# A change to a kernel

A Trainium2 kernel in raw Bass. Each change is traced through the code before it is run; then its result is given, and at the end why.

## The inputs

From the reference program:

~~~python
kernel_name = 'mk_xattn_seq_d4_seqx_r8_4c3444'
~~~

The reference program's inputs, by name, type and shape:

~~~text
x: float32 [8, 128, 256]
ctx_2048: float32 [8, 128, 256]
mask_BxS2_ik0: int32 [8, 128]
mask_BxS2_bf1: bool [8, 128]
mask_Bx1x2048_bf1: bool [8, 1, 256]
L0_xattn_Wqkv0: float32 [3072, 128]
L0_xattn_Wqkv1: float32 [3072, 128]
L0_xattn_Winj0: float32 [3072, 128]
L0_xattn_Winj1: float32 [3072, 128]
L0_xattn_Wo: float32 [128, 1024]
L0_xattn_bo: float32 [128]
L0_xattn_r_w_bias: float32 [16, 64]
L1_xattn_q_w: float32 [256, 256]
L1_xattn_q_b: float32 [256]
L1_xattn_kv_w: float32 [256, 512]
L1_xattn_kv_b: float32 [512]
L1_xattn_out_w: float32 [256, 256]
L1_xattn_out_b: float32 [256]
L1_xattn_postnorm_w: float32 [256]
L1_xattn_mlp_w1: float32 [256, 1024]
L1_xattn_mlp_b1: float32 [1024]
L1_xattn_mlp_w2: float32 [1024, 256]
L1_xattn_mlp_b2: float32 [256]
L2_xattn_ln1_w: float32 [256]
L2_xattn_ln1_b: float32 [256]
L2_xattn_q_w: float32 [256, 256]
L2_xattn_q_b: float32 [256]
L2_xattn_k_w: float32 [256, 256]
L2_xattn_k_b: float32 [256]
L2_xattn_v_w: float32 [256, 256]
L2_xattn_v_b: float32 [256]
L2_xattn_cproj_w: float32 [256, 256]
L2_xattn_cproj_b: float32 [256]
L2_xattn_ln2_w: float32 [256]
L2_xattn_ln2_b: float32 [256]
L2_xattn_fc_w: float32 [256, 1024]
L2_xattn_fc_b: float32 [1024]
L2_xattn_proj_w: float32 [1024, 256]
L2_xattn_proj_b: float32 [256]
L3_xattn_Wq: float32 [128, 128]
L3_xattn_bq: float32 [128]
L3_xattn_Wk: float32 [128, 128]
L3_xattn_bk: float32 [128]
L3_xattn_Wv: float32 [128, 128]
L3_xattn_bv: float32 [128]
~~~

## The kernel

This version passes the check below. Parts that the changes do not touch are left out, as marked.

~~~python
from contextlib import ExitStack
import concourse.bass as bass
from concourse import mybir
from concourse.alu_op_type import AluOpType as ALU
F32 = mybir.dt.float32
BF16 = mybir.dt.bfloat16
I32 = mybir.dt.int32
U8 = mybir.dt.uint8
ACT = mybir.ActivationFunctionType
AX_X = mybir.AxisListType.X
P = 128
B = 8
D = 256
NH = 16
HG = 4
NG = NH // HG
# ... lines 17 to 19 left out
GELU_A = 0.044715
# ... lines 21 to 26 left out
for _name, _n in (("vb1", D), ("ob1", D), ("pw", D), ("b2", D), ("ln1w", D), ("ln1b", D), ("vb2", D),
                  ("cb", D), ("ln2w", D), ("ln2b", D), ("pb", D), ("bv", P)):
    ROWS[_name] = (sum(n for _, n in ROWS.values()), _n)
NROWS = sum(n for _, n in ROWS.values())
# ... lines 31 to 55 stand in the diff
    with ExitStack() as stack:
        def sb(name, shape, dt=F32):
            return stack.enter_context(nc.sbuf_tensor(name, shape, dt))
        def ps(name):
            return stack.enter_context(nc.psum_tensor(name, [P, 512], F32))
        def sem(name):
            return stack.enter_context(nc.semaphore(name))
        MX = [ps(f"MX{i}") for i in range(2)]
        SC = [ps(f"SC{i}") for i in range(2)]
        PV = [ps(f"PV{i}") for i in range(2)]
        GP = [ps(f"GP{i}") for i in range(2)]
        W0 = sb("W0", [P, 6, 4, 512])
        WO = sb("WO", [P, 8, P])
        W1QK = sb("W1QK", [P, 2, 2, D])
        W1V = sb("W1V", [P, 2, D])
        W1O = sb("W1O", [P, NG, D])
        W2QKV = sb("W2QKV", [P, 3, 2, D])
        W2O = sb("W2O", [P, NG, D])
        WA = sb("WA", [P, 2, 1024])
# ... lines 75 to 78 left out
        ident = sb("ident", [P, P])
        identb = sb("identb", [P, P], BF16)
        hmask = sb("hmask", [P, 8 + 16])
# ... lines 82 to 86 left out
        A0 = work[:, 0:8 * D].rearrange("p (c l) -> p c l", l=D)
        Q12 = work[:, 0:NH * P].rearrange("p (h l) -> p h l", l=P)
        Q3 = work[:].rearrange("p (h l) -> p h l", l=D)
        X, T, G = (work[:, 1024 * i:1024 * i + 1024] for i in range(3))
# ... lines 91 to 94 left out
        hT = sb("hT", [P, 2, D])
        Q0 = sb("Q0", [P, NH, D])
        K0 = sb("K0", [P, 8, D])
        K0b = sb("K0b", [P, 2, 2, D], BF16)
        Qb = sb("Qb", [P, 2, HG, D], BF16)
        V0 = sb("V0", [P, 2, 1024])
# ... lines 101 to 105 left out
        U3 = sb("U3", [P, NG, D])
        x0, lat, junk, rec = (U3[:, i, :] for i in range(4))
        K1 = sb("K1", [P, 2, D])
        K1b = sb("K1b", [P, 2, D], BF16)
        V1 = sb("V1", [P, 2, NH, 32])
        K2 = sb("K2", [P, 2, P])
        K2b = sb("K2b", [P, 2, P], BF16)
        V2 = sb("V2", [P, NH, 32])
        K3 = sb("K3", [P, D])
        K3b = sb("K3b", [P, D], BF16)
        V3 = V1
        den = rec[:, 0:P]
        Ax = sb("Ax", [P, NG, P])
# ... lines 119 to 121 left out
        xa = sb("xa", [P, D])
        xb = sb("xb", [P, D])
        oT = sb("oT", [P, 2, P])
        x1 = sb("x1", [P, D])
# ... lines 126 to 136 left out
        b2row = sb("b2row", [P, P], BF16)
        b3row = sb("b3row", [P, D], BF16)
# ... lines 139 to 144 left out
        scratch = nc.dram_tensor("scratch", [P, NG, D], F32, kind="Internal").ap()
        def col(name, i=0):
            return cols[:, COLS[name][0] + i:COLS[name][0] + i + 1]
        def colrange(name, a, b):
            return cols[:, COLS[name][0] + a:COLS[name][0] + b]
        def row(name):
            return rows[:, ROWS[name][0]:ROWS[name][0] + ROWS[name][1]]
        ld_w0 = [sem(f"ld_w0_{i}") for i in range(6)]
        ld_proj, ld_par, ld_rows, ld_wo, ld_w1, ld_w2, ld_w3, ld_mlp, ld_ctx, ld_res, ld_msk, ld_c3, st_u3, st_out = (
            sem(n) for n in ("ld_proj", "ld_par", "ld_rows", "ld_wo", "ld_w1", "ld_w2", "ld_w3", "ld_mlp", "ld_ctx",
                             "ld_res", "ld_msk", "ld_c3", "st_u3", "st_out"))
        const_p, const_v = sem("const_p"), sem("const_v")
        mx_full = [sem(f"mx_full{i}") for i in range(2)]
        gp_full = [sem(f"gp_full{i}") for i in range(2)]
# ... lines 159 to 168 stand in the diff
        (s_msk, s_xm, s_nst, s_ninv, s_xn, s_v, s_std, s_o3) = (
            sem("s_" + n) for n in ("msk", "xm", "nst", "ninv", "xn", "v", "std", "o3"))
        v_step, p_step, f_step, v_apart, p_apart = (
            sem(n) for n in ("v_step", "p_step", "f_step", "v_apart", "p_apart"))
# ... lines 173 to 176 left out
        class Order:
# ... lines 178 to 182 left out
            def bank_taken(self, name):
# ... lines 184 to 186 left out
                if n < 0:
                    name, k = (PROJ[n], 0) if is_first(self.b) else (BODY[n], self.b - 1)
                else:
                    name = self.names[n]
# ... lines 191 to 197 stand in the diff
            return Order(LAST if is_last(b) else BODY, b * (len(BODY) // 2) + len(PROJ) // 2, b)
        prologue = Order(PROJ, 0, None)
        def mx_bank_taken(b, n):
            L, g, u = MX_UNITS[n - 2]
            k = b - 1 if n < 2 else b
            if u == "T":
                return nmT_ready, 16 * k + 4 * L + g + 1
# ... lines 205 to 213 stand in the diff
            eng.wait_ge(s, value)
        class Apart:
            def __init__(self, eng, scratch, s, per_batch):
                self.eng, self.scratch, self.s, self.per_batch = eng, scratch, s, per_batch
            def begin(self, b):
                self.b, self.n = b, 0
            def wait(self, *waits):
                for s, v in waits:
                    wait(self.eng, s, v)
                wait(self.eng, self.s, self.b * self.per_batch + self.n)
                self.eng.tensor_tensor(self.scratch, half[:], half[:], ALU.add).then_inc(self.s, 1)
                self.n += 1
            def end(self):
                assert self.n == self.per_batch, self.n
        class Chain:
            def __init__(self, eng, s, per_batch):
                self.eng, self.s, self.per_batch = eng, s, per_batch
            def begin(self, b):
                self.b, self.n = b, 0
            def step(self, instruction, apart=None):
                instruction.then_inc(self.s, 1)
                self.n += 1
                if apart is not None:
                    apart.wait((self.s, self.b * self.per_batch + self.n))
                else:
                    self.eng.wait_ge(self.s, self.b * self.per_batch + self.n)
# ... lines 240 to 246 left out
        def order_of_maxima(L):
            steps = STEPS[L]
            before = [[] for _ in range(NG * steps + 1)]
            for _, g, u in (unit for unit in MX_UNITS if unit[0] == L):
                at = g * steps - 1 if u == "T" else g * steps + u - steps - 1
                before[max(at, -1)].append((g, u))
            return before
# ... lines 254 to 268 left out
        def _(sp):
# ... lines 270 to 292 left out
            def body(b):
                wait(sp, s_V3, b)
                sp.dma_start(hT[:, :, 0:P], ctxT_in[b]).then_inc(ld_ctx, 16)
                sp.dma_start(uC[:], ctx_in[b]).then_inc(ld_ctx, 16)
                wait(sp, s_x0, b)
                sp.dma_start(zR[:], z_in[b]).then_inc(ld_res, 16)
                wait(sp, s_msk, N_MSK * b)
                sp.dma_start(m1row[0:1, :], mask1[b]).then_inc(ld_msk, 16)
                sp.dma_start(m1col[:], mask1[b].rearrange("o p -> p o")).then_inc(ld_msk, 16)
                sp.dma_start(m2row[0:1, :], mask2[b]).then_inc(ld_msk, 16)
                sp.dma_start(m2col[:], mask2[b].rearrange("o p -> p o")).then_inc(ld_msk, 16)
                sp.dma_start(m3row[:], mask3[b].to_broadcast([P, D])).then_inc(ld_msk, 16)
                for c in range(2):
# ... lines 306 to 312 stand in the diff
                    store_batch(b - 1)
                sp.wait_ge(s_x1, b + 1)
                load_mlp(w2a, w2b)
                if not is_last(b):
                    sp.wait_ge(s_x3, b + 1)
                    load_mlp(w1a, w1b)
                sp.wait_ge(s_U3, 2 * b + 2)
                sp.dma_start(scratch, U3[:]).then_inc(st_u3, 16)
                sp.wait_ge(st_u3, 16 * b + 16)
                for q in range(3):
                    for g in range(NG):
                        src = scratch.rearrange("(s r) g i -> g s r i", r=32)[g][:, 8 * q:8 * q + 8, :]
                        sp.dma_start(C3[32 * g:32 * g + 32, q, :], src).then_inc(ld_c3, 16)
            every_batch(sp, body)
            store_batch(B - 1)
            sp.wait_ge(st_out, 16 * B)
        @block.tensor
        def _(pe):
# ... lines 331 to 337 stand in the diff
                if name[0] in "qk":
                    for c in range(2):
                        piece, at = divmod((2 * i + c + (8 if name[0] == "k" else 0)) * P, 512)
                        pe.wait_ge(ld_w0[piece], 16)
                        for s in range(2):
                            dst = GP[bank][:, c * D + s * P:c * D + s * P + P]
                            pe.matmul(dst, W0[:, piece, 2 * s, at:at + P], zP[:, s * P:s * P + P],
                                      start=True, stop=False)
                            mm = pe.matmul(dst, W0[:, piece, 2 * s + 1, at:at + P], uP[:, s * P:s * P + P],
                                           start=False, stop=True)
                else:
# ... lines 349 to 351 left out
                    mm = pe.matmul(GP[bank][:], uP[:, s * P:s * P + P], W0[:, 4 + w, 2 * s + 1, :],
                                   start=False, stop=True)
                mm.then_inc(gp_full[bank], 1)
            def maxima_pass(b, L, Kb, mrow, ready):
# ... lines 356 to 364 left out
                def maxima(g, u):
                    n = MX_UNITS.index((L, g, u))
                    dst = MX[n % 2]
                    wait(pe, *mx_bank_taken(b, n))
                    if mrow is not None:
                        keys = mrow.shape[1]
                        pe.matmul(dst[:].rearrange("p (a k) -> p a k", k=keys), sel[:, HG, :],
                                  mrow.unsqueeze(1).to_broadcast([P, 512 // keys, keys]), start=True, stop=False,
                                  skip_group_check=True)
                    if L in (0, 3):
                        parts = [(HG * g + u, s) for s in range(2)]
                    else:
                        per = HG // steps
                        parts = [(HG * g + per * u + j, 0) for j in range(per)]
                    w = 512 // len(parts)
                    for j, (h, s) in enumerate(parts):
                        mm = pe.matmul(dst[:, j * w:j * w + w], Qb[:, g % 2, h % HG, s * P:s * P + P], Kb(h),
                                       start=mrow is None, stop=True, skip_group_check=True)
                    mm.then_inc(mx_full[n % 2], 1)
                def shift_rows(g):
                    n = MX_UNITS.index((L, g, "T"))
                    rows_out = MX[n % 2][:].bitcast(BF16)
                    wait(pe, *mx_bank_taken(b, n))
                    pe.wait_ge(nm_ready, 16 * b + 4 * L + g + 1)
                    for s in range(halves):
                        mm = pe.transpose(rows_out[0:8, s * P:s * P + P], nm[:, g % 2, s, :], identb[:])
                    mm.then_inc(mx_full[n % 2], 1)
                def make(g, u):
                    if u == "T":
                        shift_rows(g)
                    else:
                        if u == 0:
# ... lines 397 to 403 stand in the diff
                    heads, kc, w = unit_heads(L, g, u)
                    wait(pe, p_ready, SC_N * b + n - 1)
                    if u == 0:
                        pe.wait_ge(nmT_ready, 16 * b + 4 * L + g + 1)
                    for j, h in enumerate(heads):
                        dst = SC[n % 2][:, j * w:j * w + w]
                        pe.matmul(dst, sel[:, h % HG, :], nmT[:, g % 2, 0:w], start=True, stop=False,
                                  skip_group_check=True)
                        mm = pe.matmul(dst, K(h)[:, kc * P:kc * P + P], Qf(h), start=False, stop=True,
                                       skip_group_check=True)
                    mm.then_inc(sc_full, 1)
                def pv(g, u):
                    n = SC_BASE[L] + g * steps + u
                    heads, kc, w = unit_heads(L, g, u)
# ... lines 418 to 422 left out
                    for j, h in enumerate(heads):
                        if L == 0:
                            dst, v = PV[m % 2][64 * j:64 * j + 64, 0:D], V[:, kc, h * 64:h * 64 + 64]
                        else:
                            s = 32 * (h % HG)
                            dst, v = PV[m % 2][s:s + 32, at:at + w], V(h, kc)
                        mm = pe.matmul(dst, v, Pr[:, n % 4, j * w:j * w + w], start=(kc == 0),
                                       stop=(kc == 1 or L == 2), skip_group_check=True)
                    mm.then_inc(pv_done, 1)
                def denominator(c):
                    pe.wait_ge(ps_ready, 8 * b + c + 1)
                    for j in range(2):
                        mm = pe.matmul(PV[c % 2][64 * j:64 * j + 64, D:2 * D], ones[:],
                                       Psum[:, c % 2, j * D:j * D + D], start=True, stop=True,
                                       skip_group_check=True)
                    mm.then_inc(den_done, 1)
                def out_chunk(c):
                    bank, n = o.at("wo")
                    if c == 0:
                        pe.wait_ge(*o.bank_taken("wo"))
                        pe.wait_ge(ld_wo, 16)
                    pe.wait_ge(s_A0, 8 * b + c + 1)
                    mm = pe.matmul(GP[bank][:, 0:D], WO[:, c, :], A0[:, c, :], start=(c == 0), stop=(c == 7),
                                   skip_group_check=True)
# ... lines 447 to 459 stand in the diff
                        beside(n)
                    if L == 0 and n % 2 and n >= 3:
# ... lines 462 to 472 left out
            def maxima0(b):
                return maxima_pass(b, 0, lambda h: K0b[:, h // HG % 2, h // 2 % 2, :], None, [])
            def body(b):
                o = order_of(b)
                def fill(*names):
                    if not is_last(b):
                        for name in names:
                            project(name, o, b + 1)
                def begin(name, *ready):
                    bank, n = o.at(name)
                    pe.wait_ge(*o.bank_taken(name))
                    for s, v in ready:
                        pe.wait_ge(s, v)
                    return GP[bank], gp_full[bank]
                def transpose_pair(name, src, ready):
                    g, full = begin(name, ready)
                    for c in range(2):
                        mm = pe.transpose(g[:, c * P:c * P + P], src[:, c * P:c * P + P], ident[:])
                    mm.then_inc(full, 1)
                def heads_T(name, W, rhs, width, *ready):
                    g, full = begin(name, *ready)
                    for m in range(2):
                        for c in range(2):
                            mm = pe.matmul(g[:, m * width:m * width + width], W[:, c, m * P:m * P + P], rhs(c),
                                           start=(c == 0), stop=(c == 1), skip_group_check=True)
                    mm.then_inc(full, 1)
                def slots_out(name, W, which):
                    g, full = begin(name)
                    for s in range(NG):
                        pe.wait_ge(s_Ax, 8 * b + 4 * which + s + 1)
                        mm = pe.matmul(g[:, 0:D], Ax[:, s, :], W[:, s, :], start=(s == 0), stop=(s == NG - 1))
                    mm.then_inc(full, 1)
                def mlp_in(name, *ready):
                    g, full = begin(name, *ready)
                    for j in range(4):
                        f = 4 * int(name[1]) + j
                        for c in range(2):
                            mm = pe.matmul(g[:, j * P:j * P + P], WA[:, c, f * P:f * P + P], oT[:, c, :],
                                           start=(c == 0), stop=(c == 1), skip_group_check=True)
                    mm.then_inc(full, 1)
                def mlp_out(name, which):
                    g, full = begin(name)
                    for f in range(8):
                        if f % 4 == 0:
# ... lines 517 to 588 stand in the diff
            for name in PROJ:
                project(name, prologue, 0)
            for unit in early_maxima(None):
                maxima0(0)(*unit)
            every_batch(pe, body)
        @block.scalar
        def _(act):
            def take(o, name):
                bank, n = o.at(name)
                act.wait_ge(gp_full[bank], n + 1)
                return GP[bank]
# ... lines 600 to 614 left out
            def cast(b, L, g):
                j = 4 * L + g - 2
                k, j = (b - 1, j + 16) if j < 0 else (b, j)
                wait(act, mx_done, SC_N * k + SC_BASE[j // 4] + (j % 4 + 1) * STEPS[j // 4])
                dst = Qb[:, g % 2]
                if L == 0:
                    act.wait_ge(s_K0, 4 * b + g + 1)
                    act.activation(K0b[:, g % 2], K0[:, 2 * g:2 * g + 2, :], ACT.Copy)
# ... lines 623 to 637 stand in the diff
                    n += SC_BASE[L]
                    act.wait_ge(sc_full, SC_N * b + n + 1)
                    wait(act, pv_done, SC_N * b + n - 3)
                    if 4 <= n < 20:
                        act.wait_ge(ps_ready, 8 * b + (n - 4) // 2 + 1)
                    bias = {0: 0.0, 1: bcol[:, kc:kc + 1], 2: bcol[:, 2:3], 3: bcol[:, 3 + kc:4 + kc]}[L]
                    act.activation(Pr[:, n % 4, :], SC[n % 2][:], ACT.Exp, bias=bias, scale=scale)\
# ... lines 645 to 652 stand in the diff
                for n in range(NG * steps):
                    for g, u in order_of_maxima(L)[n]:
                        if u == "T":
                            shift_rows(b, L, g)
                    exp(n)
                    if (n + lead) % steps == 0 and 2 <= (n + lead) // steps < NG:
                        cast(b, L, (n + lead) // steps)
                    if after:
                        after(n)
            def std3(b):
                act.wait_ge(s_v, b + 1)
                wait(act, st_out, 16 * b)
                act.activation(C3[:, 3, :], C3[:, 1, :], ACT.Sqrt).then_inc(s_std, 1)
            def mlp(b, which, between):
# ... lines 667 to 673 stand in the diff
                    act.wait_ge(s_T, 4 * b + 2 * which + i + 1)
                    act.activation(T[:, h], T[:, h], ACT.Tanh, scale=GELU_C).then_inc(s_th, 1)
            def body(b):
                o = order_of(b)
                def fill(*names):
                    if not is_last(b):
                        for name in names:
                            project(name, o)
# ... lines 682 to 719 stand in the diff
                    act.activation(U3[:, 2 * i:2 * i + 2, :].rearrange("p g i -> p (g i)"), PV[(PV_BASE[3] + i) % 2][:],
                                   ACT.Copy).then_inc(s_U3, 1)
                def after(n):
# ... lines 723 to 742 left out
        def _(dve):
# ... lines 744 to 746 left out
            def take(o, name):
                bank, n = o.at(name)
                dve.wait_ge(gp_full[bank], n + 1)
                return GP[bank]
# ... lines 751 to 759 left out
            def maxima(b, L, g, u):
# ... lines 761 to 766 left out
                if halves == 2:
                    dst, a = mx[:, g % 2, :, u], 2
                else:
                    a = HG // steps
                    dst = mx[:, g % 2, 0, a * u:a * u + a]
                dve.tensor_reduce(dst, MX[n % 2][:].rearrange("p (a k) -> p a k", a=a), AX_X, ALU.max,
                                  negate=True).then_inc(mx_done, 1)
                if u == steps - 1:
                    m, hi, lo = mx[:, g % 2, 0:halves], nm[:, g % 2, 0:halves, 0:4], nm[:, g % 2, 0:halves, 4:8]
                    dve.wait_ge(mx_done, SC_N * b + SC_BASE[L] + (g + 1) * steps)
# ... lines 777 to 786 stand in the diff
                    if after_step:
                        after_step(n)
            def quotient0(b, c):
                dve.wait_ge(den_done, 8 * b + c + 1)
                wait(dve, s_Ax, 8 * b) if c == 0 else dve.wait_ge(s_A0, 8 * b + c)
                chain.step(dve.reciprocal(rec, PV[c % 2][:, D:2 * D]))
                dve.tensor_tensor(A0[:, c, :], PV[c % 2][:, 0:D], rec, ALU.mult).then_inc(s_A0, 1)
            def quotient(b, L, g):
                bank = PV[(PV_BASE[L] + g) % 2][:, 0:P]
                used = NG * (L - 1) + g
                apart.wait((s_Ax, 8 * b + used) if used else (s_A0, 8 * b + 8),
                           (pv_done, SC_N * b + SC_BASE[L] + (g + 1) * STEPS[L]))
                chain.step(dve.stream_shuffle(den, bank, [16 + r % 16 for r in range(32)]))
                chain.step(dve.reciprocal(den, den))
# ... lines 801 to 810 stand in the diff
                at = HG * (i % 3)
                if i == 3:
                    dve.wait_ge(sc_full, SC_N * b + SC_BASE[3] + 4)
                dve.scalar_tensor_tensor(
                    out=Q3[:, at:at + HG, :], in0=g[:, 0:D].unsqueeze(1).to_broadcast([P, HG, D]),
                    scalar=col("bq"), in1=hmask[:, 8 + HG * i:8 + HG * i + HG].unsqueeze(2).to_broadcast([P, HG, D]),
                    op0=ALU.add, op1=ALU.mult).then_inc(s_Qx, 1)
            def mlp(b, o, names, bias, which):
                for i, name in enumerate(names):
                    g = take(o, name)
                    h = slice(512 * i, 512 * i + 512)
                    dve.tensor_tensor(X[:, h].rearrange("p (f k) -> p f k", k=P),
                                      g[:].rearrange("p (f k) -> p f k", k=P),
                                      colrange(bias, 4 * i, 4 * i + 4).unsqueeze(2).to_broadcast([P, 4, P]),
                                      ALU.add).then_inc(s_X, 1)
# ... lines 826 to 843 stand in the diff
                dve.tensor_tensor(xb[:], xb[:], row(bias), ALU.add).then_inc(s_xb, 1)
            def end3(b):
                ending.begin(b)
                dve.wait_ge(ld_c3, 16 * 3 * NG * (b + 1))
                ending.step(dve.reciprocal(C3[:, 2, :], C3[:, 2, :]))
                ending.step(dve.tensor_tensor(C3[:, 0, :], C3[:, 0, :], C3[:, 2, :], ALU.mult))
# ... lines 850 to 860 left out
            def body(b):
# ... lines 862 to 864 left out
                def fill(*names):
                    if not is_last(b):
                        for name in names:
                            project(name, o)
                def steps0(n):
                    if n == 4:
                        wait(dve, st_u3, 16 * b)
# ... lines 872 to 875 left out
                def v1(name, kc):
                    g = take(o, name)
                    dve.tensor_tensor(V1[:, kc, :, 0:16], g[:, 0:D].rearrange("p (h d) -> p h d", d=16),
                                      row("vb1").rearrange("p (h d) -> p h d", d=16), ALU.add).then_inc(s_V1, 1)
# ... lines 880 to 891 stand in the diff
                for c in range(2):
                    ins = dve.bn_aggr(stat0[:, 12 + 2 * c:14 + 2 * c], stat0[:, 6 * c:6 * c + 6])
                chain.step(ins)
                dve.tensor_scalar(stat0[:, 16:18], stat0[:, 13:16:2], 1e-5, None, ALU.add).then_inc(s_var0, 1)
                dve.wait_ge(s_pow0, b + 1)
                for c in range(2):
# ... lines 898 to 914 stand in the diff
                dve.wait_ge(s_res1, 2 * b + 1)
# ... lines 916 to 921 stand in the diff
                                         op1=ALU.mult).then_inc(s_xb, 1)
                mlp(b, o, ("m0", "m1"), "b1", 0)
                g = take(o, "w2")
# ... lines 925 to 935 stand in the diff
                g = take(o, "o2")
# ... lines 937 to 960 stand in the diff
                apart.end()
            dve.memset(Q0[:], 0.0)
            dve.memset(nmT[:], 0.0)
            dve.memset(V1[:], 1.0)
            dve.memset(V2[:], 1.0)
# ... lines 966 to 1038 left out
    ident = np.eye(P, dtype=np.float32)
    p = np.arange(P)
    hmask = np.concatenate([p[:, None] // 16 == np.arange(8)[None], p[:, None] // 8 == np.arange(16)[None]], axis=1)
# ... lines 1042 to 1070 left out
    ident, hmask, sel = launch_constants(np)
# ... lines 1072 to 1096 left out
~~~

## The check

Each version is built for the chip and then run in the instruction-level simulator with its race detector on. The run must end, and the outputs must be finite and agree with the reference within bounds. A version can fail by a data race, a semaphore race, a deadlock, NaN or inf, wrong values, a read of memory that it has not written, or a refusal by the build. The simulator fills memory that was never written with NaN and refuses most reads of bytes that still belong to an earlier tile.

## Change 1, to the kernel above

~~~diff
--- before.py
+++ after.py
@@ -31,25 +31,25 @@
 STEPS = {0: 4, 1: 2, 2: 1, 3: 4}
 SC_BASE = {0: 0, 1: 16, 2: 24, 3: 28}
 SC_N = 44
-PV_BASE = {0: 0, 1: 8, 2: 12, 3: 16}
-PV_N = 18
+PV_BASE = {0: 0, 1: 10, 2: 14, 3: 18}
+PV_N = 20
 MX_UNITS = [(L, g, u) for L in range(4) for g in range(NG) for u in [*range(STEPS[L]), "T"]]
 MX_N = len(MX_UNITS)
 N_MSK = 7
-V_STEPS = 8 + 2 + 8 * 2 + 4 + 8
+V_STEPS = 8 + 2 + 8 * 2 + 8
 P_STEPS = 7
 F_STEPS = 7
 PROJ = [f"qp{i}" for i in range(4)] + [f"kp{i}" for i in range(4)] + [f"vp{i}" for i in range(4)]
-BODY = ["wo", PROJ[0], "x0T", "v1c", PROJ[1], PROJ[2], "q1", "k1", "v1", PROJ[3], "lat", "o1", PROJ[4], PROJ[5],
-        "oT", "m0", "m1", "k2", PROJ[6], "w2", PROJ[7], PROJ[8], "yT", "q2", "v2", PROJ[9],
-        "o2", PROJ[10], "yT2", "n0", "n1", "k3", "v3", "w4", "q3", PROJ[11]]
+BODY = ["wo", "kp0", "kp1", "kp2", "q1", "k1", "v1", "v1c", "qp0", "o1", "qp1", "oT", "vp0", "m0", "m1", "k2",
+        "vp1", "w2", "qp2", "v2", "yT", "vp2", "q2", "kp3", "o2", "k3", "yT2", "v3", "n0", "n1", "vp3", "w4",
+        "q3", "qp3"]
 LAST = [u for u in BODY if u not in PROJ]
-TAKEN = {"wo": ("x0", 1, 1), "x0T": ("hT", 1, 1), "lat": ("lat", 1, 1),
-         "q1": ("Qx", 8, 2), "k1": ("K1", 1, 1), "v1c": ("V1", 2, 1), "v1": ("V1", 2, 2), "o1": ("xa", 2, 1), "oT": ("oT", 3, 1),
+TAKEN = {"wo": ("x0", 1, 1),
+         "q1": ("Qx", 12, 4), "k1": ("K1", 1, 1), "v1": ("V1", 2, 1), "v1c": ("V1", 2, 2), "o1": ("xa", 2, 1), "oT": ("oT", 3, 1),
          "m0": ("X", 4, 1), "m1": ("X", 4, 2), "k2": ("K2", 1, 1), "w2": ("x1", 1, 1), "yT": ("oT", 3, 2),
-         "q2": ("Qx", 8, 4), "v2": ("V2", 1, 1), "o2": ("xa", 2, 2), "k3": ("K3", 1, 1),
+         "q2": ("Qx", 12, 8), "v2": ("V2", 1, 1), "o2": ("xa", 2, 2), "k3": ("K3", 1, 1),
          "yT2": ("oT", 3, 3), "n0": ("X", 4, 3), "n1": ("X", 4, 4), "v3": ("v3", 1, 1), "w4": ("x3", 1, 1),
-         "q3": ("Qx", 8, 8)}
+         "q3": ("Qx", 12, 12)}
 TAKEN.update({u: ({"q": "Q0", "k": "K0", "v": "V0"}[u[0]], 4, int(u[-1]) + 1) for u in PROJ})
 def build(nc, z_in, ctxT_in, ctx_in, mask1, mask2, mask3, w0, wo, w1qk, w1v, w1o, w1a, w1b,
           w2qkv, w2o, w2a, w2b, w3, cols_in, rows_in, ident_in, hmask_in, sel_in, out):
@@ -159,10 +159,10 @@
         sc_full, pv_done, den_done = sem("sc_full"), sem("pv_done"), sem("den_done")
         mx_done, s_hi, nm_ready, nmT_ready, p_ready, ps_ready = (
             sem(n) for n in ("mx_done", "s_hi", "nm_ready", "nmT_ready", "p_ready", "ps_ready"))
-        (s_Q0, s_Qb, s_K0, s_V0, s_A0, s_x0, s_var0, s_pow0, s_lat, s_hT, s_Qx, s_K1, s_V1, s_K2,
-         s_V2, s_K3, s_v3, s_V3, s_Ax, s_U3) = (sem("s_" + n) for n in (
-             "Q0", "Qb", "K0", "V0", "A0", "x0", "var0", "pow0", "lat", "hT", "Qx", "K1", "V1", "K2",
-             "V2", "K3", "v3", "V3", "Ax", "U3"))
+        (s_Q0, s_Qb, s_K0, s_V0, s_A0, s_x0, s_x0T, s_var0, s_pow0, s_latT, s_lat, s_hT, s_Qx, s_K1, s_K1b, s_V1, s_K2,
+         s_K2b, s_V2, s_K3, s_K3b, s_v3, s_V3, s_Ax, s_U3) = (sem("s_" + n) for n in (
+             "Q0", "Qb", "K0", "V0", "A0", "x0", "x0T", "var0", "pow0", "latT", "lat", "hT", "Qx", "K1", "K1b", "V1", "K2",
+             "K2b", "V2", "K3", "K3b", "v3", "V3", "Ax", "U3"))
         (s_res1, s_res2, s_xa, s_ssq, s_var, s_pow, s_xb, s_oT, s_X, s_sq, s_T, s_th, s_G, s_x1, s_x3) = (
             sem("s_" + n) for n in ("res1", "res2", "xa", "ssq", "var", "pow", "xb", "oT", "X", "sq", "T", "th",
                                     "G", "x1", "x3"))
@@ -191,7 +191,7 @@
                     k = (0 if self.b is None else self.b + 1) if name in PROJ else self.b
                 tile, per_batch, count = TAKEN[name]
                 return by_tile[tile], per_batch * k + count
-        by_tile = {"x0": s_x0, "lat": s_lat, "hT": s_hT, "Qx": s_Qx, "K1": s_K1, "V1": s_V1,
+        by_tile = {"x0": s_x0,  "Qx": s_Qx, "K1": s_K1, "V1": s_V1,
                    "xa": s_xa, "oT": s_oT, "X": s_X, "K2": s_K2, "x1": s_x1, "V2": s_V2, "K3": s_K3,
                    "v3": s_v3, "x3": s_x3, "Q0": s_Q0, "K0": s_K0, "V0": s_V0}
         def order_of(b):
@@ -205,9 +205,13 @@
             return mx_done, SC_N * k + SC_BASE[L] + g * STEPS[L] + u + 1
         def pv_bank_taken(b, m):
             k, m = (b - 1, m + PV_N - 2) if m < 2 else (b, m - 2)
+            if m < 8:
+                return s_A0, 8 * k + m + 1
             if m < PV_BASE[1]:
-                return s_A0, 8 * k + m + 1
-            return (s_Ax, 8 * k + m - 7) if m < PV_BASE[3] else (s_U3, 2 * k + m - 15)
+                return (s_hT, k + 1) if m == 8 else (s_lat, k + 1)
+            if m < PV_BASE[3]:
+                return s_Ax, 8 * k + m - PV_BASE[1] + 1
+            return s_U3, 2 * k + m - PV_BASE[3] + 1
         def wait(eng, s, value):
             if isinstance(value, int) and value <= 0:
                 return
@@ -306,7 +310,8 @@
                     sp.dma_start(m3col[:, c:c + 1], mask3[b][:, c * P:c * P + P].rearrange("o p -> p o"))\
                         .then_inc(ld_msk, 16)
                 if not is_last(b):
-                    sp.wait_ge(s_V0, 4 * b + 4)
+                    for s in (s_Q0, s_K0, s_V0):
+                        sp.wait_ge(s, 4 * b + 4)
                     sp.dma_start(zP[:], z_in[b + 1]).then_inc(ld_proj, 16)
                     sp.dma_start(uP[:], ctx_in[b + 1]).then_inc(ld_proj, 16)
                 if not is_first(b):
@@ -331,7 +336,7 @@
             def project(name, o, k):
                 bank, n = o.at(name)
                 i = int(name[-1])
-                if name == PROJ[0]:
+                if name in ("qp0", "kp0"):
                     pe.wait_ge(ld_proj, 32 * k + 32)
                 if n >= 1 if isinstance(n, int) else True:
                     pe.wait_ge(*o.bank_taken(name))
@@ -397,7 +402,7 @@
                             ready_group(g)
                         maxima(g, u)
                 return make
-            def attention(b, o, L, make, K, Qf, V, between=None, beside=None):
+            def attention(b, o, L, make, K, Qf, V, v_ready, between=None, beside=None, amid=None):
                 steps = STEPS[L]
                 def scores(g, u):
                     n = SC_BASE[L] + g * steps + u
@@ -447,13 +452,17 @@
                     if c == 7:
                         mm.then_inc(gp_full[bank], 1)
                 if L != 0:
-                    for unit in order_of_maxima(L)[-1]:
-                        make(*unit)
+                    for g, u in order_of_maxima(L)[-1]:
+                        if (g, u) == (0, "T") and amid:
+                            amid()
+                        make(g, u)
                 units = [(g, u) for g in range(NG) for u in range(steps)]
                 for n, (g, u) in enumerate(units):
                     for unit in order_of_maxima(L)[n]:
                         make(*unit)
                     scores(g, u)
+                    if n == 2:
+                        pe.wait_ge(*v_ready)
                     if n >= 2:
                         pv(*units[n - 2])
                     if beside:
@@ -517,72 +526,78 @@
                             pe.wait_ge(s_G, 4 * b + 2 * which + f // 4 + 1)
                         mm = pe.matmul(g[:, 0:D], G[:, f * P:f * P + P], WB[:, f, :], start=(f == 0), stop=(f == 7))
                     mm.then_inc(full, 1)
-                pe.wait_ge(s_V0, 4 * b + 4)
-                attention(b, o, 0, maxima0(b), lambda h: K0[:, h // 2, :], lambda h: Q0[:, h, :], V0,
-                          lambda: fill(PROJ[0]))
-                transpose_pair("x0T", x0, (s_x0, b + 1))
-                def v1(name, kc, *ready):
-                    g, full = begin(name, *ready)
+                attention(b, o, 0, maxima0(b), lambda h: K0[:, h // 2, :], lambda h: Q0[:, h, :], V0, (s_V0, 4 * b + 4),
+                          lambda: fill("kp0"))
+                wait(pe, *pv_bank_taken(b, 8))
+                pe.wait_ge(s_x0, b + 1)
+                for c in range(2):
+                    mm = pe.transpose(PV[0][:, c * P:c * P + P], x0[:, c * P:c * P + P], ident[:])
+                mm.then_inc(s_x0T, 1)
+                fill("kp1", "kp2")
+                heads_T("q1", W1QK[:, 0], lambda c: hT[:, c, P:D], P, (s_hT, b + 1), (ld_w1, 48))
+                heads_T("k1", W1QK[:, 1], lambda c: hT[:, c, :], D, (ld_ctx, 32 * b + 32))
+                def v1(name, kc):
+                    g, full = begin(name)
                     for c in range(2):
                         mm = pe.matmul(g[:, 0:D], hT[:, c, kc * P:kc * P + P], W1V[:, c, :],
                                        start=(c == 0), stop=(c == 1))
                     mm.then_inc(full, 1)
-                v1("v1c", 0, (ld_ctx, 32 * b + 32), (ld_w1, 48))
-                fill(PROJ[1], PROJ[2])
-                heads_T("q1", W1QK[:, 0], lambda c: hT[:, c, P:D], P, (s_hT, b + 1), (ld_w1, 48))
-                heads_T("k1", W1QK[:, 1], lambda c: hT[:, c, :], D, (ld_ctx, 32 * b + 32))
                 v1("v1", 1)
-                fill(PROJ[3])
-                g, full = begin("lat")
-                for c in range(2):
-                    mm = pe.transpose(g[:, c * P:c * P + P], hT[:, c, P:D], ident[:])
-                mm.then_inc(full, 1)
+                def amid1():
+                    wait(pe, *pv_bank_taken(b, 9))
+                    for c in range(2):
+                        mm = pe.transpose(PV[1][:, c * P:c * P + P], hT[:, c, P:D], ident[:])
+                    mm.then_inc(s_latT, 1)
+                    v1("v1c", 0)
+                    fill("qp0")
                 make = maxima_pass(b, 1, lambda h: K1b[:, h // 8, :], b1row[:],
-                                   [(s_K1, b + 1), (s_V1, 2 * b + 2), (s_msk, N_MSK * b + N_MSK - 1)])
+                                   [(s_K1b, b + 1), (s_msk, N_MSK * b + N_MSK - 1)])
                 attention(b, o, 1, make, lambda h: K1[:, h // 8, :], lambda h: Q12[:, h, :],
-                          lambda h, kc: V1[:, kc, h, :])
+                          lambda h, kc: V1[:, kc, h, :], (s_V1, 2 * b + 2), amid=amid1)
                 slots_out("o1", W1O, 0)
-                fill(PROJ[4], PROJ[5])
+                fill("qp1")
                 transpose_pair("oT", xb, (s_xb, 3 * b + 1))
+                fill("vp0")
                 mlp_in("m0", (s_oT, 3 * b + 1), (ld_mlp, 64 * b + 32))
                 mlp_in("m1")
                 heads_T("k2", W2QKV[:, 1], lambda c: hT[:, c, 0:P], P, (ld_w2, 32))
-                fill(PROJ[6])
+                fill("vp1")
                 mlp_out("w2", 0)
-                fill(PROJ[7], PROJ[8])
-                transpose_pair("yT", xb, (s_xb, 3 * b + 2))
-                heads_T("q2", W2QKV[:, 0], lambda c: oT[:, c, :], P, (s_oT, 3 * b + 2))
+                fill("qp2")
                 g, full = begin("v2")
                 for c in range(2):
                     mm = pe.matmul(g[:, 0:D], hT[:, c, 0:P], W2QKV[:, 2, c, :], start=(c == 0), stop=(c == 1))
                 mm.then_inc(full, 1)
-                fill(PROJ[9])
-                make = maxima_pass(b, 2, lambda h: K2b[:, h // 8, :], b2row[:], [(s_K2, b + 1), (s_V2, b + 1)])
-                attention(b, o, 2, make, lambda h: K2[:, h // 8, :], lambda h: Q12[:, h, :], lambda h, kc: V2[:, h, :])
+                transpose_pair("yT", xb, (s_xb, 3 * b + 2))
+                fill("vp2")
+                heads_T("q2", W2QKV[:, 0], lambda c: oT[:, c, :], P, (s_oT, 3 * b + 2))
+                fill("kp3")
+                make = maxima_pass(b, 2, lambda h: K2b[:, h // 8, :], b2row[:], [(s_K2b, b + 1)])
+                attention(b, o, 2, make, lambda h: K2[:, h // 8, :], lambda h: Q12[:, h, :],
+                          lambda h, kc: V2[:, h, :], (s_V2, b + 1))
                 slots_out("o2", W2O, 1)
-                fill(PROJ[10])
-                transpose_pair("yT2", xb, (s_xb, 3 * b + 3))
-                mlp_in("n0", (s_oT, 3 * b + 3), (ld_mlp, 64 * b + 64))
-                mlp_in("n1")
                 g, full = begin("k3", (ld_w3, 16))
                 pe.matmul(g[:, 0:D], W3[:, 1, :], uC[:], start=True, stop=True).then_inc(full, 1)
+                transpose_pair("yT2", xb, (s_xb, 3 * b + 3))
                 g, full = begin("v3")
                 for kc in range(2):
                     mm = pe.matmul(g[:, kc * P:kc * P + P], uC[:, kc * P:kc * P + P], W3[:, 2, :],
                                    start=True, stop=True, skip_group_check=True)
                 mm.then_inc(full, 1)
+                mlp_in("n0", (s_oT, 3 * b + 3), (ld_mlp, 64 * b + 64))
+                mlp_in("n1")
+                fill("vp3")
                 mlp_out("w4", 1)
                 g, full = begin("q3", (s_x3, b + 1))
                 pe.matmul(g[:, 0:D], W3[:, 0, :], x3[:], start=True, stop=True).then_inc(full, 1)
-                fill(PROJ[11])
-                make = maxima_pass(b, 3, lambda h: K3b[:], b3row[:], [(s_K3, b + 1), (s_V3, b + 1)])
+                make = maxima_pass(b, 3, lambda h: K3b[:], b3row[:], [(s_K3b, b + 1)])
                 make0 = None if is_last(b) else maxima0(b + 1)
                 def beside(n):
                     if make0:
                         for unit in early_maxima(n):
                             make0(*unit)
                 attention(b, o, 3, make, lambda h: K3[:], lambda h: Q3[:, h % 12, :], lambda h, kc: V3[:, kc, h, :],
-                          beside=beside)
+                          (s_V3, b + 1), beside=beside, amid=lambda: fill("qp3"))
             pe.wait_ge(const_v, 1)
             pe.wait_ge(const_p, 1)
             pe.wait_ge(ld_par, 64)
@@ -623,15 +638,15 @@
                     act.wait_ge(s_Q0, 4 * b + g + 1)
                     src = Q0[:, HG * g:HG * g + HG, :]
                 elif L == 3:
-                    act.wait_ge(s_Qx, 8 * b + 5 + g)
+                    act.wait_ge(s_Qx, 12 * b + 9 + g)
                     src = Q3[:, HG * (g % 3):HG * (g % 3) + HG, :]
                 else:
-                    act.wait_ge(s_Qx, 8 * b + 2 * (L - 1) + g // 2 + 1)
+                    act.wait_ge(s_Qx, 12 * b + 4 * (L - 1) + g + 1)
                     dst, src = Qb[:, g % 2, :, 0:P], Q12[:, HG * g:HG * g + HG, :]
                 act.activation(dst, src, ACT.Copy).then_inc(s_Qb, 1)
             def early(b):
                 return [lambda: cast(b, 0, 0), lambda: cast(b, 0, 1), lambda: shift_rows(b, 0, 0)]
-            def attention(b, L, scale, after=None):
+            def attention(b, L, scale, after=None, amid=None, filling=None):
                 steps = STEPS[L]
                 def exp(n):
                     kc = unit_heads(L, *divmod(n, steps))[1]
@@ -645,8 +660,12 @@
                         .then_inc(p_ready, 1)
                 if L != 0:
                     cast(b, L, 0)
+                    if amid:
+                        amid()
                     cast(b, L, 1)
                     shift_rows(b, L, 0)
+                    if filling:
+                        filling()
                 lead = steps + 2 if steps == 1 else steps + 3
                 if steps < lead - steps:
                     cast(b, L, 2)
@@ -667,7 +686,7 @@
                 for i in range(2):
                     h = slice(512 * i, 512 * i + 512)
                     act.wait_ge(s_X, 4 * b + 2 * which + i + 1)
-                    act.activation(T[:, h], X[:, h], ACT.Square).then_inc(s_sq, 1)
+                    act.activation(T[:, h], X[:, h], ACT.Square, scale=GELU_A ** 0.5).then_inc(s_sq, 1)
                 between()
                 for i in range(2):
                     h = slice(512 * i, 512 * i + 512)
@@ -682,38 +701,39 @@
                 def turned(name, dst, s):
                     g = take(o, name)
                     act.activation(dst, g[:, 0:D].rearrange("p (c k) -> p c k", c=2), ACT.Copy).then_inc(s, 1)
-                def keys(name, K, Kb, bias, width, s):
+                def keys(name, K, Kb, bias, width, s, sb):
                     g = take(o, name)
-                    n = width and len(bias)
-                    for m in range(n):
-                        for dst in (K, Kb):
-                            ins = act.activation(dst(m), g[:, m * width:m * width + width], ACT.Identity, bias=bias[m])
+                    for m in range(len(bias)):
+                        ins = act.activation(K[:, m, :], g[:, m * width:m * width + width], ACT.Identity,
+                                             bias=bias[m])
                     ins.then_inc(s, 1)
+                    act.wait_ge(s, b + 1)
+                    act.activation(Kb, K, ACT.Copy).then_inc(sb, 1)
                 attention(b, 0, 0.125)
                 if not is_first(b):
                     std3(b - 1)
-                keys("k1", lambda m: K1[:, m, :], lambda m: K1b[:, m, :], [col("kb1", 0), col("kb1", 1)], D, s_K1)
-                g = take(o, "lat")
-                act.activation(lat, g[:, 0:D], ACT.Copy).then_inc(s_lat, 1)
-                attention(b, 1, 1.0 / 16)
+                fill("kp0", "kp1", "kp2")
+                def latents():
+                    act.wait_ge(s_latT, b + 1)
+                    act.activation(lat, PV[1][:, 0:D], ACT.Copy).then_inc(s_lat, 1)
+                attention(b, 1, 1.0 / 16, amid=lambda: keys("k1", K1[:], K1b[:], [col("kb1", 0), col("kb1", 1)], D,
+                                                            s_K1, s_K1b), filling=latents)
                 act.wait_ge(s_xa, 2 * b + 1)
                 act.activation(junk, xa[:], ACT.Square, accum_out=stat[:, 0:1]).then_inc(s_ssq, 1)
-                fill(PROJ[4], PROJ[5])
                 turned("oT", oT[:], s_oT)
-                mlp(b, 0, lambda: keys("k2", lambda m: K2[:, m, :], lambda m: K2b[:, m, :],
-                                       [col("kb2", 0), col("kb2", 1)], P, s_K2))
-                fill(PROJ[6], PROJ[7], PROJ[8])
+                fill("vp0")
+                mlp(b, 0, lambda: keys("k2", K2[:], K2b[:], [col("kb2", 0), col("kb2", 1)], P, s_K2, s_K2b))
+                fill("vp1")
                 turned("yT", oT[:], s_oT)
-                fill(PROJ[9])
-                attention(b, 2, 0.25)
-                fill(PROJ[10])
+                fill("vp2")
+                attention(b, 2, 0.25, filling=lambda: fill("kp3"))
                 turned("yT2", oT[:], s_oT)
                 def squares():
                     act.wait_ge(s_v3, b + 1)
                     act.activation(V3[:, :, :, 8:16], V3[:, :, :, 0:8], ACT.Square).then_inc(s_V3, 1)
-                mlp(b, 1, lambda: keys("k3", lambda m: K3[:], lambda m: K3b[:], [col("bk")], D, s_K3))
-                squares()
-                fill(PROJ[11])
+                mlp(b, 1, lambda: (keys("k3", K3[:].unsqueeze(1), K3b[:].unsqueeze(1), [col("bk")], D, s_K3, s_K3b),
+                                   squares()))
+                fill("vp3")
                 def sums(i):
                     act.wait_ge(pv_done, SC_N * b + SC_BASE[3] + 8 * i + 8)
                     wait(act, st_u3, 16 * b)
@@ -777,10 +797,12 @@
                     dve.tensor_copy(hi, m).then_inc(s_hi, 1)
                     dve.wait_ge(s_hi, 16 * b + 4 * L + g + 1)
                     dve.tensor_tensor(lo, m, hi, ALU.subtract).then_inc(nm_ready, 1)
-            def attention(b, L, after_step=None):
+            def attention(b, L, after_step=None, amid=lambda: None):
                 if L != 0:
-                    for unit in order_of_maxima(L)[-1]:
-                        maxima(b, L, *unit)
+                    for g, u in order_of_maxima(L)[-1]:
+                        if (g, u) == (0, "T"):
+                            amid()
+                        maxima(b, L, g, u)
                 for n in range(NG * STEPS[L]):
                     for unit in order_of_maxima(L)[n]:
                         maxima(b, L, *unit)
@@ -801,10 +823,12 @@
                 dve.tensor_tensor(Ax[:, g, :], bank, den, ALU.mult).then_inc(s_Ax, 1)
             def blocks12(o, name, bias):
                 g = take(o, name)
-                for i in range(2):
+                for i in range(NG):
                     dve.scalar_tensor_tensor(
-                        out=Q12[:, 8 * i:8 * i + 8, :], in0=g[:, i * P:i * P + P].unsqueeze(1).to_broadcast([P, 8, P]),
-                        scalar=col(bias, i), in1=hmask[:, 0:8].unsqueeze(2).to_broadcast([P, 8, P]),
+                        out=Q12[:, HG * i:HG * i + HG, :],
+                        in0=g[:, i // 2 * P:i // 2 * P + P].unsqueeze(1).to_broadcast([P, HG, P]),
+                        scalar=col(bias, i // 2),
+                        in1=hmask[:, HG * (i % 2):HG * (i % 2) + HG].unsqueeze(2).to_broadcast([P, HG, P]),
                         op0=ALU.add, op1=ALU.mult).then_inc(s_Qx, 1)
             def block3(b, o, i):
                 g = take(o, "q3")
@@ -826,18 +850,19 @@
                 for i in range(2):
                     h = slice(512 * i, 512 * i + 512)
                     dve.wait_ge(s_sq, 4 * b + 2 * which + i + 1)
-                    chain.step(dve.tensor_scalar(T[:, h], T[:, h], GELU_A, 1.0, ALU.mult, ALU.add))
-                    dve.tensor_tensor(T[:, h], T[:, h], X[:, h], ALU.mult).then_inc(s_T, 1)
+                    dve.scalar_tensor_tensor(out=T[:, h], in0=T[:, h], scalar=1.0, in1=X[:, h], op0=ALU.add,
+                                             op1=ALU.mult).then_inc(s_T, 1)
                 for i in range(2):
                     h = slice(512 * i, 512 * i + 512)
                     dve.wait_ge(s_th, 4 * b + 2 * which + i + 1)
                     dve.scalar_tensor_tensor(out=G[:, h], in0=T[:, h], scalar=1.0, in1=X[:, h], op0=ALU.add,
                                              op1=ALU.mult).then_inc(s_G, 1)
-            def layer_norm(b, src, ready, w, bias, k):
+            def layer_norm(b, src, ready, w, bias, k, meanwhile=lambda: None):
                 dve.wait_ge(*ready)
                 chain.step(dve.bn_stats(stat[:, 8:14], src[:]), apart)
                 chain.step(dve.bn_aggr(stat[:, 14:16], stat[:, 8:14]))
                 dve.tensor_scalar(stat[:, 1:2], stat[:, 15:16], 1e-5, None, ALU.add).then_inc(s_var, 1)
+                meanwhile()
                 dve.wait_ge(s_pow, 3 * b + k)
                 chain.step(dve.tensor_scalar(xb[:], src[:], stat[:, 14:15], stat[:, 2:3], ALU.subtract, ALU.mult))
                 chain.step(dve.tensor_tensor(xb[:], xb[:], row(w), ALU.mult))
@@ -880,12 +905,12 @@
                 attention(b, 0, steps0)
                 for c in (6, 7):
                     quotient0(b, c)
-                fill(PROJ[0])
                 dve.wait_ge(ld_res, 16 * b + 16)
                 g = take(o, "wo")
                 dve.scalar_tensor_tensor(out=x0, in0=g[:, 0:D], scalar=col("bo"), in1=zR[:], op0=ALU.add,
                                          op1=ALU.add).then_inc(s_x0, 1)
-                g = take(o, "x0T")
+                dve.wait_ge(s_x0T, b + 1)
+                g = PV[0]
                 for c in range(2):
                     ins = dve.bn_stats(stat0[:, 6 * c:6 * c + 6], g[:, c * P:c * P + P])
                 chain.step(ins, apart)
@@ -898,17 +923,14 @@
                     ins = dve.tensor_scalar(hT[:, c, P:D], g[:, c * P:c * P + P], stat0[:, 12 + 2 * c:13 + 2 * c],
                                             stat0[:, 18 + c:19 + c], ALU.subtract, ALU.mult)
                 ins.then_inc(s_hT, 1)
-                v1("v1c", 0)
-                fill(PROJ[1], PROJ[2])
                 blocks12(o, "q1", "qb1")
                 v1("v1", 1)
-                fill(PROJ[3])
                 def steps1(n):
                     if n >= 4 and n % 2 == 0:
                         quotient(b, 1, (n - 4) // 2)
                     if n == 5 and not is_first(b):
                         output3(b - 1)
-                attention(b, 1, steps1)
+                attention(b, 1, steps1, lambda: (v1("v1c", 0), fill("qp0")))
                 quotient(b, 1, 2)
                 quotient(b, 1, 3)
                 g = take(o, "o1")
@@ -916,6 +938,7 @@
                 dve.tensor_tensor(xa[:], g[:, 0:D], res1[:], ALU.add).then_inc(s_xa, 1)
                 dve.wait_ge(s_ssq, b + 1)
                 dve.tensor_scalar(stat[:, 1:2], stat[:, 0:1], 1.0 / D, 1e-6, ALU.mult, ALU.add).then_inc(s_var, 1)
+                fill("qp1")
                 dve.wait_ge(s_pow, 3 * b + 1)
                 dve.wait_ge(s_xa, 2 * b + 1)
                 dve.scalar_tensor_tensor(out=xb[:], in0=xa[:], scalar=stat[:, 2:3], in1=row("pw"), op0=ALU.mult,
@@ -925,11 +948,13 @@
                 dve.wait_ge(s_res2, 2 * b + 1)
                 dve.scalar_tensor_tensor(out=x1[:], in0=g[:, 0:D], scalar=0.5, in1=res2[:], op0=ALU.mult,
                                          op1=ALU.add).then_inc(s_x1, 1)
-                layer_norm(b, x1, (s_x1, b + 1), "ln1w", "ln1b", 2)
+                def meanwhile():
+                    fill("qp2")
+                    g = take(o, "v2")
+                    dve.tensor_tensor(V2[:, :, 0:16], g[:, 0:D].rearrange("p (h d) -> p h d", d=16),
+                                      row("vb2").rearrange("p (h d) -> p h d", d=16), ALU.add).then_inc(s_V2, 1)
+                layer_norm(b, x1, (s_x1, b + 1), "ln1w", "ln1b", 2, meanwhile)
                 blocks12(o, "q2", "qb2")
-                g = take(o, "v2")
-                dve.tensor_tensor(V2[:, :, 0:16], g[:, 0:D].rearrange("p (h d) -> p h d", d=16),
-                                  row("vb2").rearrange("p (h d) -> p h d", d=16), ALU.add).then_inc(s_V2, 1)
                 attention(b, 2, lambda n: quotient(b, 2, n - 3) if n == 3 else None)
                 for g in (1, 2, 3):
                     quotient(b, 2, g)
@@ -937,24 +962,26 @@
                 dve.wait_ge(s_res1, 2 * b + 2)
                 dve.tensor_tensor(xa[:], g[:, 0:D], res1[:], ALU.add).then_inc(s_xa, 1)
                 layer_norm(b, xa, (s_xa, 2 * b + 2), "ln2w", "ln2b", 3)
-                mlp(b, o, ("n0", "n1"), "fcb", 1)
                 g = take(o, "v3")
                 dve.tensor_tensor(V3[:, :, :, 0:8], g[:, 0:D].rearrange("p (c h d) -> p c h d", c=2, d=8),
                                   row("bv").rearrange("p (h d) -> p h d", d=8).unsqueeze(1)
                                   .to_broadcast([P, 2, NH, 8]), ALU.add).then_inc(s_v3, 1)
+                mlp(b, o, ("n0", "n1"), "fcb", 1)
                 g = take(o, "w4")
                 dve.wait_ge(s_res2, 2 * b + 2)
                 dve.scalar_tensor_tensor(out=x3[:], in0=g[:, 0:D], scalar=0.5, in1=res2[:], op0=ALU.mult,
                                          op1=ALU.add).then_inc(s_x3, 1)
-                for i in range(3):
+                for i in range(2):
                     block3(b, o, i)
                 def steps3(n):
+                    if n == 0:
+                        fill("qp3")
                     if n == 3:
                         block3(b, o, 3)
                     if not is_last(b):
                         for unit in early_maxima(n):
                             maxima(b + 1, 0, *unit)
-                attention(b, 3, steps3)
+                attention(b, 3, steps3, lambda: block3(b, o, 2))
                 dve.wait_ge(s_nst, 3 * b + 3)
                 dve.reciprocal(stat[:, 7:8], stat[:, 6:7]).then_inc(s_ninv, 1)
                 chain.end()
~~~

### Trace

1. The diff, in order.
 - Constants: PV_BASE/PV_N gain two PV slots (8, 9). V_STEPS drops 4. BODY is reordered to 34 names without x0T and lat. TAKEN has new Qx counts.
 - Semaphores: s_x0T, s_latT, s_K1b, s_K2b, s_K3b are added; by_tile loses lat and hT.
 - pv_bank_taken: slots 8 and 9 map to s_hT and s_lat.
 - SP: the zP/uP reload waits on s_Q0, s_K0, s_V0.
 - PE: project waits ld_proj at qp0 and kp0; attention gets v_ready and amid; the body is reordered, with x0T in PV[0] and lat in PV[1].
 - ACT: cast counts, `amid`/`filling`, scaled Square, keys split into K then Kb, squares moved into between.
 - DVE: attention amid, four-piece blocks12, fused T step, meanwhile, v3 before the second mlp, block3(2) in amid.

2. Chain count. Per batch the printed steps are quotient0 8, the stat0 pair 2, quotient 2 × 8 = 16 and layer_norm 4 × 2 = 8. The total is 34. V_STEPS = 8+2+16+8 = 34, and the removed mlp steps were 2 × 2 = 4. The counts agree.

3. PV slots. Slot 8 (PV[0]) waits for slot 6: s_A0 ≥ 8b+7. Slot 9 waits for s_A0 ≥ 8b+8. Slot 10 waits for slot 8: s_hT ≥ b+1, the last DVE reader of PV[0]. Slot 11 waits for s_lat ≥ b+1. Slot 12 gives s_Ax ≥ 8b+1, slot 19 gives 8b+8. Slot 0 of batch b gives s_U3 ≥ 2(b-1)+1. All name the right reader, so the Trainium skill's PSUM page, which makes two engines in one bank and quadrant an error, is respected here.

4. Does kp0 overwrite qp3's bank too early? At n = -1 the code gives `(BODY[n], self.b - 1)`, so s_Q0 ≥ 4(b-1)+4 = 4b, although batch b's qp3 brings the count to 4b+4. The removed `pe.wait_ge(s_V0, 4 * b + 4)` had covered the corresponding case. However, project("kp0") first waits ld_proj ≥ 32(b+1)+32, and SP issues that load only after `sp.wait_ge(s, 4 * b + 4)` for s_Q0, s_K0 and s_V0. In the last batch index 1 is q1, held by s_hT. That closes the suspicion.

5. V0 and K0 without the opening wait. The first pv comes at n = 2, just after `pe.wait_ge(*v_ready)` with s_V0 ≥ 4b+4. K0 and Q0 of group g are covered by cast's waits on s_K0 and s_Q0, then nmT_ready. ACT rewrites K0 for b+1 only after exp(15) has waited for all sixteen L0 scores. Both are ordered.

6. GELU algebra. Square with scale √A gives A·x². The fused DVE step gives (A·x²+1)·x, the former value. X was written by DVE and is reached through s_X, ACT's Square, then s_sq, so the read is ordered.

7. Qx counts. blocks12 adds 4 for q1 and 4 for q2, block3 adds 4: 12 per batch. cast waits 12b+4(L-1)+g+1 for L = 1, 2 and 12b+9+g for L = 3, matching HG-head pieces. Block 2 is written in DVE's L = 3 amid, and cast(3,2) waits 12b+11. These agree.

8. GP order. BODY with indices: 0 wo, 1 kp0, 2 kp1, 3 kp2, 4 q1, 5 k1, 6 v1, 7 v1c, 8 qp0, 9 o1, 10 qp1, 11 oT, 12 vp0, 13 m0, 14 m1, 15 k2, 16 vp1, 17 w2, 18 qp2, 19 v2, 20 yT, 21 vp2, 22 q2, 23 kp3, 24 o2, 25 k3, 26 yT2, 27 v3, 28 n0, 29 n1, 30 vp3, 31 w4, 32 q3, 33 qp3. PE begins the units in exactly this order. Two banks alternate, so index i waits for the consumer of i-2. The body of `at` is left out, but `gp_full` at n+1 per bank, the half-length base `len(BODY) // 2` and the negative indices into the last names all rest on that alternation.

9. Early part of a batch. q1 (4) waits for kp1 consumed by ACT after attention 0. k1 (5) waits for kp2. v1c (7) waits for s_K1, given by ACT's amid, which needs only cast(1,0) before it. qp0 (8) waits for v1's s_V1 2b+1. DVE computes nm for group 0 before its own amid. PE's shift_rows(0) therefore finds its input. No cycle arises.

10. Middle part. m0 (13) waits for oT and m1 (14) for vp0, which ACT fills before mlp. k2 (15) waits for m0's s_X. w2 (17) waits for k2's s_K2, which ACT gives in `between` after m0 and m1 have raised s_X; both precede w2 on PE. That order flows.

11. Late part, batch 0. k3 (25) waits for kp3, consumed in ACT's filling of L = 2. yT2 (26) waits for o2 (s_xa 2). v3 (27) waits for k3: TAKEN["k3"] = ("K3", 1, 1), hence s_K3 ≥ 1. Who raises s_K3? Only `keys("k3", ...)`, placed in the between of ACT's `mlp(b, 1, ...)`. Before `between()`, ACT runs `act.wait_ge(s_X, 4 * b + 2 * which + i + 1)` with which = 1: s_X ≥ 3, then 4.

12. Who raises s_X to 3? The only printed increments are in DVE's mlp; the first call left s_X at 2. The second starts with take(o, "n0"). PE issues `mlp_in("n0", ...)` after v3, and PE is standing in begin("v3"). DVE is also ahead of that mlp in `take(o, "v3")`. The ring is PE at v3 → s_K3 → ACT at s_X ≥ 3 → DVE at v3's gp_full → PE. The former order n0, n1, k3, v3 let s_X rise first.

13. Could another batch form escape it? LAST holds k3 at 15, yT2 at 16 and v3 at 17, the same distance of two. No schedule dependence enters: each engine is held by program order.

14. Weighing: steps 2 to 10 yield no earlier fault, and the late ring is certain in the first batch on every schedule. The forecast is that the engines stop for ever at v3, before any output is stored.

Verdict before the run: it deadlocks (chance of passing: 3 in 100).

### Result

The version deadlocked.

~~~text
DeadlockException: Deadlock detected!
simulate(): machine quiescent with 28 timeline(s) still parked — deadlock:
  core 0 I-1064: parked on SemWait { wait: SyncWait { sync_type: semaphore, id: 154, ant_name: Some("s_K3"), wait_mode: sem_ge_imm, wait_value: Some(1), wait_reg: None }, receive_overhead_ns: 29 }
  core 0 I-3698: parked on SemWait { wait: SyncWait { sync_type: semaphore, id: 168, ant_name: Some("s_X"), wait_mode: sem_ge_imm, wait_value: Some(3), wait_reg: None }, receive_overhead_ns: 8 }
[cut]
~~~

## Trying a fix

Step 12 already found this ring. I-1064, parked on `s_K3` at least 1, fits PE in `begin("v3")`; I-3698, parked on `s_X` at least 3, fits ACT's `mlp(b, 1, ...)`, which holds `keys("k3", ...)` back in `between()`. The keys must be taken before that wait, keeping PE's new order.

~~~diff
--- before.py
+++ after.py
@@ -728,10 +728,10 @@
                 fill("vp2")
                 attention(b, 2, 0.25, filling=lambda: fill("kp3"))
+                keys("k3", K3[:].unsqueeze(1), K3b[:].unsqueeze(1), [col("bk")], D, s_K3, s_K3b)
                 turned("yT2", oT[:], s_oT)
                 def squares():
                     act.wait_ge(s_v3, b + 1)
                     act.activation(V3[:, :, :, 8:16], V3[:, :, :, 0:8], ACT.Square).then_inc(s_V3, 1)
-                mlp(b, 1, lambda: (keys("k3", K3[:].unsqueeze(1), K3b[:].unsqueeze(1), [col("bk")], D, s_K3, s_K3b),
-                                   squares()))
+                mlp(b, 1, squares)
                 fill("vp3")
                 def sums(i):
~~~

ACT now takes k3 right after kp3, in PE's order, so `s_K3` rises without `s_X`. PE passes v3, DVE takes it and reaches its second `mlp`. The earlier write of K3 and K3b still follows the previous batch's last scores, which `exp` waited for. `squares` needs only `s_v3`, raised before that `mlp`. The remaining risk is a fault in layer 3 or the next batch that the stop hid, likely small. Chance of passing: 84 in 100.

The patched version passed the check.

The run confirms that the ring is gone and that no other fault shows in the check; the patched version was not run on a chip. The patch cures the fault and keeps PE's new order. It gives up k3's place between ACT's Square and Tanh passes, where `between()` ran it. From the code, just after `turned("yT2", ...)` would serve too, since PE issues yT2 before v3; that was not run.

## Why change 1 failed

The rule comes from the kernel's own bank order: a unit on GP waits for the reader of the unit two places earlier, and `"k3": ("K3", 1, 1)` makes that reader ACT for v3. The earlier order n0, n1, k3, v3 protected these lines: v3's bank was freed by n1, and only w4's bank wait was on `s_K3`, after n0 and n1. In-order streams and semaphores form the ring, so a chip would hang too (not run).

The trace in hindsight. Steps 11 and 12 decided it and hold. Recounted: BODY has 34 names, with k3, yT2, v3 at 25, 26, 27; LAST has them at 15, 16, 17; the chain steps sum to 34. Step 8 leans on the left-out body of `at`, and the wait at v3 fits the alternation it assumed. Step 13's claim for LAST was not run in the failing form, since batch 0 stops first.

To carry over. When units that share alternating banks are reordered on the producing or a consuming engine, take for each unit the semaphore of the unit two places earlier and check that its consumer raises it without first waiting, directly or through another engine, for that unit itself or anything the producer issues after it.
